# A change to a kernel

A Trainium2 kernel in raw Bass. Each change is traced through the code before it is run; then its result is given, and at the end why.

## The inputs

From the reference program:

~~~python
kernel_name = 'mk_conv_seq_d2_conv_nchw128_9ff37a'
~~~

The reference program's inputs, by name, type and shape:

~~~text
x: float32 [16, 128, 56, 56]
L0_conv_pos_w: float32 [128, 1, 3, 3]
L0_conv_pos_b: float32 [128]
L0_conv_ln1_g: float32 [128]
L0_conv_ln1_b: float32 [128]
L0_conv_qkv_w: float32 [128, 384]
L0_conv_qkv_b: float32 [384]
L0_conv_lepe_w: float32 [128, 1, 5, 5]
L0_conv_lepe_b: float32 [128]
L0_conv_wo_w: float32 [128, 128]
L0_conv_wo_b: float32 [128]
L0_conv_ln2_g: float32 [128]
L0_conv_ln2_b: float32 [128]
L0_conv_mlp_w1: float32 [128, 384]
L0_conv_mlp_b1: float32 [384]
L0_conv_mlp_w2: float32 [384, 128]
L0_conv_mlp_b2: float32 [128]
L1_conv_conv_w: float32 [128, 128, 3, 3]
L1_conv_conv_b: float32 [128]
L1_conv_gn_w: float32 [128]
L1_conv_gn_b: float32 [128]
L1_conv_in_proj_w: float32 [64, 16]
L1_conv_conv1d_w: float32 [32, 1, 4]
L1_conv_conv1d_b: float32 [32]
L1_conv_x_proj_w: float32 [33, 32]
L1_conv_dt_proj_w: float32 [32, 1]
L1_conv_dt_proj_b: float32 [32]
L1_conv_A_log: float32 [32, 16]
L1_conv_D: float32 [32]
L1_conv_out_proj_w: float32 [16, 32]
~~~

## The kernel

This version passes the check below. Parts that the changes do not touch are left out, as marked.

~~~python
from contextlib import ExitStack
import concourse.bass as bass
from concourse import mybir
FP32 = mybir.dt.float32
BF16 = mybir.dt.bfloat16
U32 = mybir.dt.uint32
ALU = mybir.AluOpType
ACT = mybir.ActivationFunctionType
AXX = mybir.AxisListType.X
IMGS, C, H, W = 16, 128, 56, 56
PIX = H * W
NWIN, WS = 7, 8
WPIX = WS * WS
P2 = NWIN * NWIN
STRIP = WS * W
HEADS, HD, TOPK = 4, 32, 4
# ... lines 17 to 23 left out
ONE = 1
# ... lines 25 to 38 left out
def layer0(nc, d, x3_dram, ys_dram):
    ctx = ExitStack()
    with ctx:
        def sb(name, shape, dt=FP32):
            return ctx.enter_context(nc.sbuf_tensor(name, shape, dt))
        sems = []
        def sem(name):
            sems.append(ctx.enter_context(nc.semaphore(name)))
            return sems[-1]
        score = ctx.enter_context(nc.psum_tensor("score", [C, HEADS, 512], FP32))
        turn = ctx.enter_context(nc.psum_tensor("turn", [C, 2 * HEADS, C], FP32))
        upper = [ctx.enter_context(nc.psum_tensor(f"upper{i}", [C, 512], FP32)) for i in range(2)]
        PTAP = 5
        VTAP = LEPE_TAPS - PTAP
        CUTS = (0, 19, 38, H)
        THIRDS = len(CUTS) - 1
        LEPES = VTAP * THIRDS
        EARLY, EACH = 4 * THIRDS, 2
        def taken(p):
            return min(EARLY + EACH * (p + 1), LEPES)
        bank = [score[:, i] for i in range(HEADS)]
        bank += [turn[:, HEADS * i:HEADS * (i + 1)].rearrange("c j m -> c (j m)") for i in range(2)]
        bank += [x[:, :] for x in upper]
        vec = sb("vec", [C, NV])
        ident = sb("ident", [C, C])
        centre = sb("centre", [C, C])
        mean = sb("mean", [C, C])
        wqkv = sb("wqkv", [C, 3 * C])
        wo = sb("wo", [C, C])
        w1 = sb("w1", [C, MLP * C])
        w2 = sb("w2", [C, MLP, C])
        wconv = sb("wconv", [C, 9, C])
        fb = sb("fb", [C, 6])
        fbq = sb("fbq", [C, 1])
        obias = sb("obias", [C, 1])
        epsc = sb("epsc", [C, 1])
        wc1 = sb("wc1", [C, 1])
        wtap = sb("wtap", [C, PTAP, C])
        xpad = sb("xpad", [C, H + 2, W + 2])
        x1 = sb("x1", [C, H, W])
        qs = sb("qs", [C, P2, WPIX])
        kv = sb("kv", [C, P2, 2, WPIX])
        vpad = sb("vpad", [C, H + 4, W + 4])
        oacc = sb("oacc", [C, H, W])
# ... lines 83 to 91 stand in the diff
        lg = sb("lg", [P2, P2])
        mx8 = sb("mx8", [P2, 8])
        ix8 = sb("ix8", [P2, 8], U32)
        ixrow = sb("ixrow", [1, P2 * TOPK], U32)
        nmax = sb("nmax", [C, 2, HEADS])
        prob = sb("prob", [C, 2, HEADS, TOPK * WPIX])
        psums = sb("psums", [C, 2, HEADS])
        rinv = sb("rinv", [C, 2, HEADS])
        SLOTS = 3
        kvsel = sb("kvsel", [C, SLOTS, 2, 2, TOPK * WPIX])
        vT = sb("vT", [2 * WPIX, 2, 2, TOPK // 2, C])
        pT = sb("pT", [2 * WPIX, 2, 2 * HEADS, C])
        hid = sb("hid", [C, 2, MLP, STRIP])
        s_gate = sem("s_gate")
        s_w = sem("s_w")
        s_prep = sem("s_prep")
        s_fb = sem("s_fb")
        s_fold = sem("s_fold")
        s_x = sem("s_x")
        s_pos = sem("s_pos")
        s_cen = sem("s_cen")
        s_sq = sem("s_sq")
        s_var = sem("s_var")
        s_ln = sem("s_ln")
        s_rs = sem("s_rs")
        s_xn = sem("s_xn")
        s_q = sem("s_q")
        s_qk = sem("s_qk")
        s_v = sem("s_v")
        s_xw = sem("s_xw")
        s_qw = sem("s_qw")
        s_qwe = sem("s_qwe")
        s_lg = sem("s_lg")
        s_top = sem("s_top")
        s_ix = sem("s_ix")
        s_kv = [sem(f"s_kv{i}") for i in range(SLOTS)]
        s_kg = [ctx.enter_context(nc.semaphore(f"s_kg{i}")) for i in range(SLOTS)]
        s_s = sem("s_s")
        s_m = sem("s_m")
        s_p = sem("s_p")
        s_ri = sem("s_ri")
        s_pt = sem("s_pt")
        s_pte = sem("s_pte")
        s_vt = sem("s_vt")
        s_vte = sem("s_vte")
        s_o = sem("s_o")
        s_nm = sem("s_nm")
        s_oa = sem("s_oa")
        s_lepe = sem("s_lepe")
        s_wo = sem("s_wo")
        s_x2 = sem("s_x2")
        s_xn2 = sem("s_xn2")
        s_h = sem("s_h")
        s_g = sem("s_g")
        s_y2 = sem("s_y2")
        s_x3 = sem("s_x3")
        s_cv = sem("s_cv")
        s_ys = sem("s_ys")
        s_zero = sem("s_zero")
        s_x3o = sem("s_x3o")
        s_yso = sem("s_yso")
# ... lines 153 to 158 stand in the diff
            return min(2, P2 - 2 * p)
        def rows(p):
            return slice(0, WPIX * wins(p))
        def gathered(b, p, j):
            same = [x for x in range(p % SLOTS, PAIRS, SLOTS) if wins(x) > j]
            return (1 - j) * ONE + 16 * TOPK * (b * len(same) + len([x for x in same if x <= p]))
        PTAPS = [(k // 3 - 1, k % 3 - 1) for k in range(POS_TAPS)]
        HEAD, BETWEEN, CONVS = 4, 3, SN * POS_TAPS
        GROUP = 4
        def places(k):
            first, end = 2 * GROUP * k, min(2 * GROUP * (k + 1), P2)
            return [(r, max(first, NWIN * r) - NWIN * r, min(end, NWIN * r + NWIN) - NWIN * r,
                     max(first, NWIN * r) - first) for r in range(first // NWIN, (end - 1) // NWIN + 1)]
        GROUPS = -(-PAIRS // GROUP)
        MERGES = sum(len(places(k)) for k in range(GROUPS))
        def merges(k):
            return sum(len(places(x)) for x in range(k))
        N_W = 9
        def chosen(engine, w, windows):
            return nc.values_load_multi_w_load_instructions(
                ixrow[0:1, bass.ds(w * TOPK, TOPK * windows)], engines=[engine], min_val=0, max_val=P2 - 1,
                skip_runtime_bounds_check_because="max_index gives places among a row's P2 scores")[1]
        def gathers(eng, kind, b, j):
            def gather(slot, at):
                for t in range(TOPK):
                    eng.dma_start(kvsel[:, slot, j, :, WPIX * t:WPIX * (t + 1)].unsqueeze(1),
                                  kv[:, bass.ds(at[t], 1), :, :]).then_inc((s_kv, s_kg)[j][slot], 16)
            per = 2 * TOPK
            eng.wait_ge(s_vt, ONE + PAIRS * b)
            eng.sem_inc(s_gate, 1)
            at = chosen(kind, 0, 2 * SLOTS)
            for i in range(SLOTS):
                gather(i, at[per * i + TOPK * j:per * (i + 1)])
            with eng.Fori(0, (PAIRS - 1) // SLOTS - 1) as k:
                at = chosen(kind, (k + 1) * 2 * SLOTS, 2 * SLOTS)
                for i in range(SLOTS):
                    eng.wait_ge(s_vt, ONE + b * PAIRS + k * SLOTS + i + 1)
                    gather(i, at[per * i + TOPK * j:per * (i + 1)])
            if j == 0:
                eng.wait_ge(s_vt, ONE + b * PAIRS + PAIRS - SLOTS)
                eng.sem_inc(s_gate, 1)
# ... lines 200 to 202 left out
        def _(sp):
            for dst, src in ((vec, "vecs"), (ident, "ident"), (centre, "centre"), (mean, "mean"),
# ... lines 205 to 216 left out
                with sp.Fori(0, G) as bg:
                    b = bq * G + bg
                    sp.wait_ge(s_top, ONE + 3 * (b + 1))
                    sp.dma_start(ixrow[0:1, :].rearrange("a (p k) -> a p k", k=TOPK), ix8[:, 0:TOPK]
                                 ).then_inc(s_ix, 16)
                    sp.wait_ge(s_ix, ONE + 16 * (b + 1))
                    sp.wait_ge(s_qk, ONE + 3 * SN * (b + 1))
                    sp.sem_inc(s_gate, 1)
                    gathers(sp, mybir.EngineType.SP, b, 0)
                    sp.wait_ge(s_pos, ONE + (b + 2) * POS_TAPS)
                    load((b + 2) % IMGS)
                    sp.wait_ge(s_x3, ONE + SN * (b + 1))
                    sp.dma_start(x3_dram[bass.ds(b, 1)].rearrange("a c (h w) -> c (a h) w", w=W),
                                 x3pad[:, 1:H + 1, 1:W + 1]).then_inc(s_x3o, 16)
            sp.wait_ge(s_x3o, ONE + 16 * IMGS)
            sp.wait_ge(s_x, ONE + 16 * (IMGS + 2))
        @block.gpsimd
        def _(pool):
            for x in sems:
                pool.sem_inc(x, ONE)
            nc.gpsimd.memset(vpad[:, :, :], 0.0)
            nc.gpsimd.memset(ysb[:, :], 0.0)
            nc.gpsimd.memset(epsc[:, :], EPS_LN)
            nc.gpsimd.memset(x3pad[:, :, :], 0.0)
            nc.gpsimd.memset(xpad[:, :, :], 0.0).then_inc(s_zero, 1)
            with pool.Fori(0, NB) as bq:
                with pool.Fori(0, G) as bg:
                    b = bq * G + bg
                    pool.wait_ge(s_ix, ONE + 16 * (b + 1))
                    pool.wait_ge(s_qk, ONE + 3 * SN * (b + 1))
                    pool.sem_inc(s_gate, 1)
                    gathers(pool, mybir.EngineType.Pool, b, 1)
        @block.scalar
        def _(act):
            act.wait_ge(s_zero, ONE + 1)
            act.wait_ge(s_w, ONE + 16 * N_W)
            act.wait_ge(s_fold, ONE + 1)
            for j in range(3):
                nc.scalar.activation(fb[:, j:j + 1], bank[0][:, j:j + 1], ACT.Identity, bias=v("qkv_b", j))
            for j in range(3):
                m = nc.scalar.activation(fb[:, 3 + j:4 + j], bank[0][:, 3 + j:4 + j], ACT.Identity, bias=v("mb1", j))
            m.then_inc(s_fb, 1)
# ... lines 259 to 274 stand in the diff
                if p >= 2:
                    act.wait_ge(s_pt, ONE + n - 1)
                for h in range(HEADS):
                    nc.scalar.activation(prob[rows(p), u, h], score[rows(p), h, 0:TOPK * WPIX], ACT.Exp,
                                         bias=nmax[rows(p), u, h:h + 1], accum_out=psums[rows(p), u, h:h + 1]
                                         ).then_inc(s_p, 1)
            def turned(b, p):
                n, u = b * PAIRS + p, p % 2
                act.wait_ge(s_pt, ONE + n + 1)
                if p >= 2:
                    act.wait_ge(s_o, ONE + n - 1)
                nc.scalar.activation(pT[:, u, :, rows(p)], turn[:, :, rows(p)], ACT.Copy).then_inc(s_pte, 1)
                act.wait_ge(s_vt, ONE + n + 1)
                nc.scalar.activation(vT[:, u, 0:wins(p)].rearrange("k j c m -> k (j c m)"),
                                     bank[6][:, 0:2 * C * wins(p)], ACT.Copy).then_inc(s_vte, 1)
            def project(b, s):
                act.wait_ge(s_q, ONE + b * 3 * SN + 3 * s + 1)
                nc.scalar.activation(qs[:, NWIN * s:NWIN * (s + 1), :].rearrange("c w k -> c (w k)"),
                                     bank[3][:, 0:STRIP], ACT.Identity, bias=fbq[:, 0:1], scale=SCALE
                                     ).then_inc(s_qk, 1)
                mine = slice(NWIN * s, NWIN * (s + 1))
                act.wait_ge(s_q, ONE + b * 3 * SN + 3 * s + 2)
                nc.scalar.activation(kv[:, mine, 0, :], bank[4][:, 0:STRIP].rearrange("c (w k) -> c w k", w=NWIN),
                                     ACT.Identity, bias=fb[:, 1:2]).then_inc(s_qk, 1)
                act.wait_ge(s_q, ONE + b * 3 * SN + 3 * s + 3)
                nc.scalar.activation(kv[:, mine, 1, :], bank[5][:, 0:STRIP].rearrange("c (w k) -> c w k", w=NWIN),
                                     ACT.Copy).then_inc(s_qk, 1)
            def route(b):
                act.wait_ge(s_qw, ONE + 2 * b + 2)
                for j in range(2):
                    nc.scalar.activation(qw[:, j], bank[0][:, j * 64:j * 64 + P2], ACT.Identity,
                                         bias=fb[:, j:j + 1], scale=1.0 / WPIX).then_inc(s_qwe, 1)
            def convolved(b, s):
                act.wait_ge(s_cv, ONE + b * SN + s + 1)
                p = bank[6 + (s + 1) % 2]
                at = s * STRIP
                lo, up = slice(0, 64), slice(64, 128)
                n = STRIP if s < SN - 1 else STRIP - WPIX
                nc.scalar.activation(ysb[lo, at:at + n], p[lo, 0:n], ACT.Identity, bias=v("conv_b", rows=lo))
                if n < STRIP:
                    nc.scalar.activation(ysb[up, 0:WPIX], p[lo, n:STRIP], ACT.Identity,
                                         bias=v("conv_b", rows=lo))
                nc.scalar.activation(ysb[up, WPIX + at:WPIX + at + STRIP], p[up, 0:STRIP], ACT.Identity,
                                     bias=v("conv_b", rows=up)).then_inc(s_ys, 1)
            act.preload_act_table_set("natural_log_exp_and_others")
            for s in range(SN):
                norm(0, s, 0)
                project(0, s)
            route(0)
            with act.Fori(0, NB) as bq:
                with act.Fori(0, G) as bg:
                    b = bq * G + bg
                    for p in range(PAIRS + 1):
                        if p < PAIRS:
# ... lines 329 to 336 stand in the diff
                            if s >= 2:
                                act.wait_ge(s_y2, ONE + b * SN + s - 1)
                            nc.scalar.activation(hid[:, s % 2, j], bank[3 + j][:, 0:STRIP], ACT.Gelu,
                                                 bias=fb[:, 3 + j:4 + j]).then_inc(s_g, 1)
                    act.preload_act_table_set("natural_log_exp_and_others")
                    act.wait_ge(s_yso, ONE + 16 * b)
                    done = 0
                    for s in range(SN):
                        norm(b + 1, s, 0)
                        while (done + 1) * POS_TAPS <= HEAD + 2 * BETWEEN * (s + 1):
                            convolved(b, done)
                            done += 1
                        project(b + 1, s)
                    route(b + 1)
                    for s in range(done, SN):
                        convolved(b, s)
                    act.wait_ge(s_ys, ONE + SN * (b + 1))
                    act.dma_start(ys_dram[bass.ds(bq, 1), :, :, bass.ds(bg, 1), :].rearrange("q j c g p -> c (q j g) p"),
                                  ysb[:, :].rearrange("c (j p) -> c j p", p=CPX)).then_inc(s_yso, 16)
            act.wait_ge(s_yso, ONE + 16 * IMGS)
        @block.vector
        def _(dve):
            dve.wait_ge(s_w, ONE + 16 * N_W)
            dve.wait_ge(s_fold, ONE + 1)
            nc.vector.tensor_scalar(out=wqkv[:, :], in0=wqkv[:, :], scalar1=v("g1"), scalar2=None, op0=ALU.mult)
            nc.vector.tensor_scalar(out=w1[:, :], in0=w1[:, :], scalar1=v("g2"), scalar2=None, op0=ALU.mult)
            nc.vector.tensor_scalar(out=wc1[:, :], in0=v("pos_w", 4), scalar1=1.0, scalar2=None, op0=ALU.add
                                    ).then_inc(s_prep, 1)
            dve.wait_ge(s_fb, ONE + 1)
            nc.vector.tensor_tensor(out=obias[:, :], in0=fb[:, 2:3], in1=v("lepe_b"), op=ALU.add).then_inc(s_prep, 1)
            dve.wait_ge(s_prep, ONE + 2)
            for i in range(PTAP):
                m = nc.vector.tensor_scalar(out=wtap[:, i], in0=ident[:, :], scalar1=v("lepe_w", VTAP + i), scalar2=None,
                                            op0=ALU.mult)
            m.then_inc(s_prep, 1)
            def largest(b, p):
                n, u = b * PAIRS + p, p % 2
                dve.wait_ge(s_s, ONE + n + 1)
                nc.vector.tensor_reduce(out=nmax[rows(p), u], in_=score[rows(p), :, 0:TOPK * WPIX], axis=AXX, op=ALU.max,
                                        negate=True).then_inc(s_m, 1)
            def share(b, p):
                n, u = b * PAIRS + p, p % 2
# ... lines 379 to 381 left out
                for h in range(HEADS):
                    now = prob[rows(p), u, h]
                    m = nc.vector.tensor_scalar(out=now, in0=now, scalar1=rinv[rows(p), u, h:h + 1], scalar2=None,
                                                op0=ALU.mult)
                m.then_inc(s_nm, 1)
            def lepe(b, m, p=None):
# ... lines 388 to 390 left out
                if k == 0:
                    dve.wait_ge(s_wo, ONE + b * SN)
                    nc.vector.tensor_scalar(out=oacc[:, lo:up, :], in0=src, scalar1=v("lepe_w"), scalar2=obias[:, 0:1],
                                            op0=ALU.mult, op1=ALU.add).then_inc(s_lepe, 1)
                else:
# ... lines 396 to 398 left out
                    nc.vector.scalar_tensor_tensor(out=oacc[:, lo:up, :], in0=src, scalar=v("lepe_w", k),
                                                   in1=oacc[:, lo:up, :], op0=ALU.mult, op1=ALU.add).then_inc(s_lepe, 1)
# ... lines 401 to 405 left out
            def merge(b, k):
                dve.wait_ge(s_o, ONE + b * PAIRS + ended(k) + 1)
                dve.wait_ge(s_lepe, ONE + b * LEPES + taken(ended(k) + LAG - 1))
                for r, c0, c1, at in places(k):
                    dst = oacc[:, WS * r:WS * (r + 1), WS * c0:WS * c1].rearrange("c y (w x) -> c w y x", x=WS)
                    nc.vector.tensor_tensor(
                        out=dst, in0=bank[7][:, WPIX * at:WPIX * (at + c1 - c0)].rearrange(
                            "c (w y x) -> c w y x", y=WS, x=WS), in1=dst, op=ALU.add).then_inc(s_oa, 1)
            def positions(b, n):
                if n == 0:
                    dve.wait_ge(s_x, ONE + 16 * (b + 1))
                    dve.wait_ge(s_x2, ONE + SN * b)
                    nc.vector.tensor_scalar(out=x1[:, :, :], in0=xpad[:, 1:H + 1, 1:W + 1], scalar1=wc1[:, 0:1],
                                            scalar2=v("pos_b"), op0=ALU.mult, op1=ALU.add).then_inc(s_pos, 1)
                else:
# ... lines 421 to 423 left out
                    nc.vector.scalar_tensor_tensor(
                        out=x1[:, :, :], in0=xpad[:, 1 + dy:1 + dy + H, 1 + dx:1 + dx + W],
                        scalar=v("pos_w", k), in1=x1[:, :, :], op0=ALU.mult, op1=ALU.add).then_inc(s_pos, 1)
            def by_window(ap):
                return ap.rearrange("c (y w x) -> c w y x", y=WS, w=NWIN)
            def normalise(b, s):
                dve.wait_ge(s_rs, ONE + b * 2 * SN + s + 1)
# ... lines 431 to 435 left out
                nc.vector.tensor_tensor(out=xn[:, s % 2].rearrange("c w (y x) -> c w y x", y=WS),
                                        in0=by_window(bank[s % 2][:, 0:STRIP]), in1=by_window(rstd[:, s % 2]),
                                        op=ALU.mult).then_inc(s_xn, 1)
            def sums(b, s):
                dve.wait_ge(s_xn, ONE + b * SN + s + 1)
# ... lines 441 to 449 left out
            def front(b):
# ... lines 451 to 455 left out
                image_of_values(b, SN - 1)
                dve.wait_ge(s_v, ONE + SN * (b + 1))
                for m in range(THIRDS):
                    lepe(b, m)
                dve.wait_ge(s_lg, ONE + b + 1)
                nc.vector.tensor_copy(lg[:, :], bank[0][0:P2, 128:128 + P2]).then_inc(s_top, 1)
                dve.wait_ge(s_top, ONE + 3 * b + 1)
                dve.sem_inc(s_gate, 1)
                nc.vector.max(out=mx8[:, :], in_=lg[:, :]).then_inc(s_top, 1)
                dve.wait_ge(s_top, ONE + 3 * b + 2)
                dve.wait_ge(s_ix, ONE + 16 * b)
                dve.sem_inc(s_gate, 1)
                nc.vector.max_index(out=ix8[:, :], in_max=mx8[:, :], in_values=lg[:, :]).then_inc(s_top, 1)
                for m in range(THIRDS, EARLY):
                    lepe(b, m)
            for n in range(POS_TAPS):
                positions(0, n)
            front(0)
            with dve.Fori(0, NB) as bq:
                with dve.Fori(0, G) as bg:
                    b = bq * G + bg
                    for p in range(PAIRS + LAG):
                        for k in range(GROUPS):
                            if ended(k) + LAG == p:
                                merge(b, k)
                        if 1 <= p <= PAIRS:
                            share(b, p - 1)
                        if p < PAIRS:
                            largest(b, p)
                        for m in range(taken(p - 1), taken(p)):
                            lepe(b, m, p)
                    dve.wait_ge(s_x3o, ONE + 16 * b)
                    dve.wait_ge(s_cv, ONE + SN * b)
                    def second(s):
                        return x3pad[:, 1 + WS * s:1 + WS * (s + 1), 1:W + 1]
                    def strip(ap):
                        return ap.rearrange("c (y x) -> c y x", x=W)
                    def residual(s):
                        dve.wait_ge(s_wo, ONE + b * SN + s + 1)
                        nc.vector.scalar_tensor_tensor(out=second(s), in0=strip(bank[6 + s % 2][:, 0:STRIP]),
                                                       scalar=v("wo_b"), in1=x1[:, WS * s:WS * (s + 1), :],
# ... lines 497 to 508 stand in the diff
                        positions(b + 1, s + 1)
                        dve.wait_ge(s_y2, ONE + b * SN + s + 1)
                        dve.wait_ge(s_x2, ONE + b * SN + s + 1)
                        nc.vector.scalar_tensor_tensor(out=second(s), in0=strip(bank[6 + s % 2][:, 0:STRIP]),
                                                       scalar=v("mb2"), in1=second(s), op0=ALU.add, op1=ALU.add
                                                       ).then_inc(s_x3, 1)
                    positions(b + 1, POS_TAPS - 1)
                    front(b + 1)
        @block.tensor
        def _(pe):
            pe.wait_ge(s_w, ONE + 16 * N_W)
            for j in range(3):
                nc.tensor.matmul(bank[0][:, j:j + 1], wqkv[:, j * C:(j + 1) * C], v("b1"), start=True, stop=True)
            for j in range(3):
                m = nc.tensor.matmul(bank[0][:, 3 + j:4 + j], w1[:, j * C:(j + 1) * C], v("b2"), start=True, stop=True)
            m.then_inc(s_fold, 1)
            pe.wait_ge(s_fb, ONE + 1)
            pe.wait_ge(s_prep, ONE + 3)
            def strip_of(t, s):
                return t[:, WS * s:WS * (s + 1), :].rearrange("c y x -> c (y x)")
# ... lines 529 to 547 stand in the diff
                x_s = xn[:, s % 2].rearrange("c w k -> c (w k)")
                for j in range(3):
                    if s == 0:
                        pe.wait_ge(s_g, ONE + b * MLP * SN)
                    else:
                        pe.wait_ge(s_qk, ONE + b * 3 * SN + 3 * (s - 1) + j + 1)
                    nc.tensor.matmul(bank[3 + j][:, 0:STRIP], wqkv[:, j * C:(j + 1) * C], x_s,
                                     start=True, stop=True).then_inc(s_q, 1)
            def means(b):
                pe.wait_ge(s_xw, ONE + SN * (b + 1))
                for j in range(2):
                    nc.tensor.matmul(bank[0][:, 64 * j:64 * j + P2], wqkv[:, j * C:(j + 1) * C], xw[:, :],
                                     start=True, stop=True).then_inc(s_qw, 1)
            def logits(b):
                pe.wait_ge(s_qwe, ONE + 2 * b + 2)
                nc.tensor.matmul(bank[0][0:P2, 128:128 + P2], qw[:, 0], qw[:, 1], start=True, stop=True
                                 ).then_inc(s_lg, 1)
            def taps(b, first, end):
                for i in range(first, end):
                    s, k = divmod(i, POS_TAPS)
                    dy, dx = PTAPS[k]
                    if k == 0:
                        pe.wait_ge(s_x3, ONE + b * SN + (SN - 1 if s == 0 else SN))
                        if s >= 2:
                            pe.wait_ge(s_ys, ONE + b * SN + s - 1)
                    m = nc.tensor.matmul(bank[6 + (s + 1) % 2][:, 0:STRIP], wconv[:, k],
                                         x3pad[:, 1 + WS * s + dy:1 + WS * (s + 1) + dy, 1 + dx:1 + dx + W],
                                         start=(k == 0), stop=(k == POS_TAPS - 1))
                    if k == POS_TAPS - 1:
                        m.then_inc(s_cv, 1)
            pe.wait_ge(s_pos, ONE + POS_TAPS)
            for s in range(SN):
                cen(0, s, 0)
                var(0, s, 0)
                qkv(0, s)
            means(0)
            logits(0)
            with pe.Fori(0, NB) as bq:
                with pe.Fori(0, G) as bg:
                    b = bq * G + bg
                    def scores(p):
                        n, slot = b * PAIRS + p, p % SLOTS
# ... lines 590 to 611 left out
                    def values(p):
# ... lines 613 to 616 left out
                        for j in range(wins(p)):
                            for c in range(2):
                                m = nc.tensor.transpose(bank[6][:, C * (2 * j + c):C * (2 * j + c + 1)],
                                                        kvsel[:, slot, j, 1, C * c:C * (c + 1)], ident[:, :])
                        m.then_inc(s_vt, 1)
                    def attend(p):
                        n, u = b * PAIRS + p, p % 2
                        pe.wait_ge(s_vte, ONE + n + 1)
                        for j in range(wins(p)):
                            w = 2 * (p % GROUP) + j
                            for c in range(2):
                                for h in range(HEADS):
                                    head = slice(HD * h, HD * (h + 1))
                                    m = nc.tensor.matmul(bank[7][head, WPIX * w:WPIX * (w + 1)], vT[:, u, j, c, head],
                                                         pT[:, u, 2 * h + c, WPIX * j:WPIX * (j + 1)],
                                                         start=False, stop=(c == 1), skip_group_check=True)
                        m.then_inc(s_o, 1)
                    def convolve(p):
                        k, step = divmod(p, GROUP)
                        steps = min(GROUP, PAIRS - GROUP * k)
                        if step == 0:
                            pe.wait_ge(s_oa, ONE + b * MERGES + merges(k))
                        for i in range(PTAP):
                            if (i + 1) * steps // (PTAP + 1) != step:
                                continue
                            dy, dx = divmod(VTAP + i, 5)
                            for x, (r, c0, c1, at) in enumerate(places(k)):
                                nc.tensor.matmul(
                                    bank[7][:, WPIX * at:WPIX * (at + c1 - c0)], wtap[:, i],
                                    vpad[:, WS * r + dy:WS * (r + 1) + dy, WS * c0 + dx:WS * c1 + dx].rearrange(
                                        "c y (w x) -> c w y x", x=WS), start=(i == 0 and x == 0), stop=False,
                                    skip_group_check=True)
                    pe.wait_ge(s_qk, ONE + 3 * SN * (b + 1))
                    pe.wait_ge(s_v, ONE + SN * (b + 1))
                    pe.wait_ge(s_ys, ONE + SN * b)
                    pe.sem_inc(s_gate, 1)
                    for p in range(PAIRS + 2):
                        if p < PAIRS:
                            scores(p)
                        if 1 <= p <= PAIRS:
                            transposes(p - 1)
                            values(p - 1)
                        if p >= 2:
                            convolve(p - 2)
                            attend(p - 2)
                    def project(s):
                        if s >= 2:
                            pe.wait_ge(s_x2, ONE + b * SN + s - 1)
                        nc.tensor.matmul(bank[6 + s % 2][:, 0:STRIP], wo[:, :], strip_of(oacc, s),
                                         start=True, stop=True).then_inc(s_wo, 1)
                    pe.wait_ge(s_oa, ONE + MERGES * (b + 1))
                    pe.wait_ge(s_lepe, ONE + LEPES * (b + 1))
# ... lines 669 to 685 stand in the diff
                    hidden(0)
                    for s in range(SN):
                        if s + 1 < SN:
                            hidden(s + 1)
                        pe.wait_ge(s_g, ONE + b * MLP * SN + (s + 1) * MLP)
                        if s >= 2:
                            pe.wait_ge(s_x3, ONE + b * SN + s - 1)
                        for j in range(MLP):
                            m = nc.tensor.matmul(bank[6 + s % 2][:, 0:STRIP], w2[:, j], hid[:, s % 2, j],
                                                 start=(j == 0), stop=(j == MLP - 1))
                        m.then_inc(s_y2, 1)
                    at = HEAD
                    taps(b, 0, at)
                    pe.wait_ge(s_pos, ONE + POS_TAPS * (b + 2))
                    for s in range(SN):
                        cen(b + 1, s, 0)
                        taps(b, at, at + BETWEEN)
                        var(b + 1, s, 0)
                        taps(b, at + BETWEEN, at + 2 * BETWEEN)
                        qkv(b + 1, s)
                        at += 2 * BETWEEN
                    taps(b, at, at + 2)
                    means(b + 1)
                    taps(b, at + 2, at + 4)
                    logits(b + 1)
                    taps(b, at + 4, CONVS)
def sequences(nc, d, ys_dram, xr_dram):
    ctx = ExitStack()
    with ctx:
        def sb(name, shape, dt=FP32):
            return ctx.enter_context(nc.sbuf_tensor("b_" + name, shape, dt))
        def bank(name):
            return ctx.enter_context(nc.psum_tensor("b_" + name, [C, 512], FP32))
        sems = []
        def sem(name):
            sems.append(ctx.enter_context(nc.semaphore("b_" + name)))
            return sems[-1]
        NCH = NB * CHUNKS
        HT = TOK // 2
        MH = C // 2
        UNITS, PAIRS, Q = DI, DI // 2, 4
# ... lines 727 to 730 left out
        ub = [bank(f"ub{i}") for i in range(3)]
        db = [bank(f"db{i}") for i in range(2)]
        misc = bank("misc")
# ... lines 734 to 882 left out
        def _(pool):
            for x in reversed(sems):
                pool.sem_inc(x, ONE)
            def inputs(n, par):
# ... lines 887 to 889 left out
                nc.gpsimd.tensor_tensor(out=uu[:, :], in0=dt[:, :], in1=xc[:, par].rearrange("c m t -> c (m t)"),
                                        op=ALU.mult).then_inc(s_u, 1)
# ... lines 892 to 901 left out
            def products(n, par, j):
# ... lines 903 to 906 left out
                nc.gpsimd.tensor_tensor(out=now, in0=now, in1=cn[:, par, :].unsqueeze(1).broadcast_to([C, 2, HT]),
                                        op=ALU.mult).then_inc(s_pm, 1)
# ... lines 909 to 928 left out
        def _(act):
# ... lines 930 to 947 left out
            nc.scalar.activation(negA[:, :], ub[1][:, 256:288], ACT.Exp).then_inc(s_p2, 1)
            act.wait_ge(s_p2, ONE + 2)
            nc.scalar.activation(negA[:, :], negA[:, :], ACT.Copy, scale=-1.0).then_inc(s_p2, 1)
# ... lines 951 to 959 left out
            def convolved(n, par):
                for h in range(2):
# ... lines 962 to 964 left out
                    nc.scalar.activation(xc[:, par, :, h:T:2],
                                         (misc, db[0])[h][:, :].rearrange("c (q m) -> c m q", m=C),
                                         ACT.Silu, bias=vp[:, 0:1]).then_inc(s_xe, 1)
# ... lines 968 to 977 left out
            def stepped(n, h):
# ... lines 979 to 981 left out
                nc.scalar.activation(pre[:, HT * h:HT * (h + 1)], misc[:, :], ACT.Identity, bias=vp[:, 1:2]
                                     ).then_inc(s_pre, 1)
            def softplus(n, k):
# ... lines 985 to 988 left out
                elif k == 1:
                    act.wait_ge(s_el, ONE + 3 * n + 1)
                    nc.scalar.activation(sp_[:, :], sp_[:, :], ACT.Exp, scale=-1.0).then_inc(s_el, 1)
                else:
                    act.wait_ge(s_el, ONE + 3 * n + 2)
                    nc.scalar.activation(sp_[:, :], sp_[:, :], ACT.Ln, bias=1.0).then_inc(s_el, 1)
# ... lines 995 to 1006 left out
            def decay(n, k):
# ... lines 1008 to 1011 left out
                nc.scalar.activation(later(dA[:, k % DEEP, :]), later(db[k % 2][:, :]), ACT.Exp,
                                     scale=negA[:, 8 * q + e:8 * q + e + 1]).then_inc(s_a, 1)
# ... lines 1014 to 1096 left out
        def _(dve):
# ... lines 1098 to 1101 left out
            nc.vector.tensor_tensor(out=xpdt[:, :], in0=xpdt[:, :], in1=dtw[:, :], op=ALU.mult).then_inc(s_p1, 1)
            for i in range(5):
                nc.vector.tensor_tensor(out=new(wtap[:, i]), in0=old(taps[:, i]), in1=old(wx[:, :]), op=ALU.mult)
# ... lines 1105 to 1107 left out
            nc.vector.tensor_scalar(out=diag_d[:, :], in0=ident[:, :], scalar1=vp[:, 2:3], scalar2=None, op0=ALU.mult
# ... lines 1109 to 1113 left out
            def gate(n, par):
# ... lines 1115 to 1118 left out
                nc.vector.tensor_tensor(out=ym[:, :, :].rearrange("c t m -> c m t"),
                                        in0=acc[:, :].rearrange("c (m t) -> c m t", t=T), in1=zs[:, par], op=ALU.mult
                                        ).then_inc(s_ym, 1)
            def states_in(n, par, k):
# ... lines 1123 to 1126 left out
                nc.vector.tensor_tensor(out=here[:, :], in0=here[:, :], in1=bn[:, (par + k // UNITS) % 3, :], op=ALU.mult
                                        ).then_inc(s_bk, 1)
            def recur(n, par, k):
# ... lines 1130 to 1133 left out
                nc.vector.tensor_tensor_scan(hh[:, k // 2 % PDEEP, HT * (k % 2):HT * (k % 2 + 1)], dA[:, k % DEEP, :],
                                             ub[(UNITS * par + k) % 3][:, :], 0.0, ALU.mult, ALU.add
# ... lines 1136 to 1151 left out
        def _(pe):
# ... lines 1153 to 1189 left out
            def gates(n, h):
                if h == 1:
                    pe.wait_ge(s_xe, ONE + 2 * n + 1)
                elif not is_first(n):
# ... lines 1194 to 1248 left out
            def project(n, part, free, value):
                if part == 0:
                    pe.wait_ge(s_ym, ONE + n + 1)
                    pe.wait_ge(free, value)
                for t in range(4 * part, 4 * part + 4):
                    m = nc.tensor.matmul(misc[:, G * K * t:G * K * (t + 1)], ym[:, t, :], wout[:, :],
                                         start=True, stop=True)
                if part == 1:
                    m.then_inc(s_o, 1)
# ... lines 1258 to 1277 left out
            def body(n, par):
                first, more = is_first(n), before_end(n, 1)
                nxt = (par + 1) % 3
                for s in range(UNITS):
# ... lines 1282 to 1315 left out
                    if s in (12, 13) and not first:
                        if more:
                            project(n - 1, s - 12, s_pre, ONE + 2 * n + 4)
                        else:
                            project(n - 1, s - 12, s_bn, ONE + 2 * n + 2)
# ... lines 1321 to 1334 left out
            for part in range(2):
                project(NCH - 1, part, s_oe, ONE + NCH - 1)
def normalise(nc, d, x3_dram, xr_dram, out):
    ctx = ExitStack()
    with ctx:
        def sb(name, shape, dt=FP32):
            return ctx.enter_context(nc.sbuf_tensor("c_" + name, shape, dt))
# ... lines 1342 to 1346 left out
        S = 2
# ... lines 1348 to 1366 left out
        s_ln = sem("ln")
# ... lines 1368 to 1413 left out
        def _(act):
# ... lines 1415 to 1420 left out
            def body(b, q, g, u):
                act.preload_act_table_set("natural_log_exp_and_others")
                act.wait_ge(s_m, ONE + 2 * b + 2)
                nc.scalar.activation(rs[:, u], var[:, u], ACT.Ln, bias=eps[:, 0:1], scale=-1.0).then_inc(s_ln, 1)
                act.wait_ge(s_ln, ONE + 2 * b + 1)
                nc.scalar.activation(rs[:, u], rs[:, u], ACT.Exp, scale=-0.5).then_inc(s_ln, 1)
                act.wait_ge(s_sc, ONE + 3 * b + 3)
                act.wait_ge(s_out[u], ONE + 32 * (2 * q + g // 2 + 1))
                nc.scalar.activation(res[:, u, :], xr[:, u, :], ACT.Silu, bias=shift[:, u], scale=sc[:, u]
# ... lines 1430 to 1435 left out
        def _(dve):
            dve.wait_ge(s_w, ONE + 16 * N_W)
            nc.vector.memset(eps[:, :], EPS_GN)
            def body(b, q, g, u):
                dve.wait_ge(s_x[u], ONE + 16 * LOADS * (2 * q + g // 2 + 1))
                for j in range(7):
                    nc.vector.bn_stats(out=stats[:, u, j, :], in_=xr[:, u, STRIP * j:STRIP * (j + 1)]
# ... lines 1443 to 1447 left out
                nc.vector.scalar_tensor_tensor(out=mv[:, u, 1:2], in0=mv[:, u, 0:1], scalar=mv[:, u, 0:1],
                                               in1=mv[:, u, 1:2], op0=ALU.mult, op1=ALU.add).then_inc(s_st, 1)
# ... lines 1450 to 1452 left out
                nc.vector.scalar_tensor_tensor(out=var[:, u], in0=msq[:, u, 0:1], scalar=msq[:, u, 0:1],
                                               in1=msq[:, u, 1:2], op0=ALU.mult, op1=ALU.subtract,
                                               ).then_inc(s_m, 1)
                dve.wait_ge(s_ln, ONE + 2 * b + 2)
                nc.vector.tensor_tensor(out=sc[:, u], in0=rs[:, u], in1=v("gn_w"), op=ALU.mult).then_inc(s_sc, 1)
                dve.wait_ge(s_sc, ONE + 3 * b + 1)
                nc.vector.tensor_tensor(out=shift[:, u], in0=msq[:, u, 0:1], in1=sc[:, u], op=ALU.mult
# ... lines 1460 to 1475 left out
def kernel(**inputs):
# ... lines 1477 to 1525 left out
    data = {
        "x": a["x"], "vecs": vecs, "ident": eye,
        "centre": (eye - f32(1.0 / C)).astype(f32), "mean": np.full((C, C), 1.0 / C, f32),
# ... lines 1529 to 1545 left out
~~~

## The check

Each version is built for the chip and then run in the instruction-level simulator with its race detector on. The run must end, and the outputs must be finite and agree with the reference within bounds. A version can fail by a data race, a semaphore race, a deadlock, NaN or inf, wrong values, a read of memory that it has not written, or a refusal by the build. The simulator fills memory that was never written with NaN and refuses most reads of bytes that still belong to an earlier tile.

## Change 1, to the kernel above

~~~diff
--- before.py
+++ after.py
@@ -83,9 +83,9 @@
         xn2 = sb("xn2", [C, P2, WPIX])
         x3pad = sb("x3pad", [C, H + 2, W + 2])
         ysb = sb("ysb", [C, SPX])
-        sq = sb("sq", [C, 2, STRIP])
-        lnv = sb("lnv", [C, STRIP])
-        rstd = sb("rstd", [C, 2, STRIP])
+        sq = sb("sq", [C, 3, STRIP])
+        lnv = sb("lnv", [C, 2, STRIP])
+        rstd = sb("rstd", [C, 3, STRIP])
         xn = sb("xn", [C, 2, NWIN, WPIX])
         xw = sb("xw", [C, P2])
         qw = sb("qw", [C, 2, P2])
@@ -153,6 +153,12 @@
         def v(name, i=0, n=1, rows=slice(None)):
             at = _V[name][0] + i
             return vec[rows, at:at + n]
+        def deep(second):
+            return 3 if second else 2
+        def centred(s, second):
+            return bank[(0, 1, 5)[s % 3] if second else s % 2][:, 0:STRIP]
+        def spread(s, second):
+            return bank[(2, 3)[s % 2] if second else 2][:, 0:STRIP]
         SN = NWIN
         PAIRS = (P2 + 1) // 2
         def wins(p):
@@ -259,16 +265,20 @@
             act.wait_ge(s_fb, ONE + 1)
             nc.scalar.activation(fbq[:, :], fb[:, 0:1], ACT.Copy, scale=SCALE).then_inc(s_fb, 1)
             act.wait_ge(s_fb, ONE + 2)
+            def square(b, s, second):
+                act.wait_ge(s_cen, ONE + b * 2 * SN + s + SN * second + 1)
+                nc.scalar.activation(sq[:, s % deep(second)], centred(s, second), ACT.Square).then_inc(s_sq, 1)
+            def scale(b, s, second):
+                n = b * 2 * SN + s + SN * second + 1
+                act.wait_ge(s_var, ONE + n)
+                nc.scalar.activation(lnv[:, s % 2], spread(s, second), ACT.Ln, bias=epsc[:, 0:1]).then_inc(s_ln, 1)
+                act.wait_ge(s_ln, ONE + n)
+                if s >= deep(second):
+                    act.wait_ge(s_xn2 if second else s_xn, ONE + b * SN + s - deep(second) + 1)
+                nc.scalar.activation(rstd[:, s % deep(second)], lnv[:, s % 2], ACT.Exp, scale=-0.5).then_inc(s_rs, 1)
             def norm(b, s, second):
-                n = b * 2 * SN + s + SN * second + 1
-                act.wait_ge(s_cen, ONE + n)
-                nc.scalar.activation(sq[:, s % 2], bank[s % 2][:, 0:STRIP], ACT.Square).then_inc(s_sq, 1)
-                act.wait_ge(s_var, ONE + n)
-                nc.scalar.activation(lnv[:, :], bank[2][:, 0:STRIP], ACT.Ln, bias=epsc[:, 0:1]).then_inc(s_ln, 1)
-                act.wait_ge(s_ln, ONE + n)
-                if s >= 2:
-                    act.wait_ge(s_xn2 if second else s_xn, b * SN + s - 1)
-                nc.scalar.activation(rstd[:, s % 2], lnv[:, :], ACT.Exp, scale=-0.5).then_inc(s_rs, 1)
+                square(b, s, second)
+                scale(b, s, second)
             def weights(b, p):
                 n, u = b * PAIRS + p, p % 2
                 act.wait_ge(s_m, ONE + n + 1)
@@ -329,8 +339,12 @@
                             weights(b, p)
                         if p >= 1:
                             turned(b, p - 1)
+                    square(b, 0, 1)
+                    square(b, 1, 1)
                     for s in range(SN):
-                        norm(b, s, 1)
+                        if s + 2 < SN:
+                            square(b, s + 2, 1)
+                        scale(b, s, 1)
                     for s in range(SN):
                         for j in range(MLP):
                             act.wait_ge(s_h, ONE + b * MLP * SN + s * MLP + j + 1)
@@ -497,12 +511,13 @@
                                                        op0=ALU.add, op1=ALU.add).then_inc(s_x2, 1)
                     residual(0)
                     residual(1)
+                    residual(2)
                     for s in range(SN):
-                        if s + 2 < SN:
-                            residual(s + 2)
+                        if s + 3 < SN:
+                            residual(s + 3)
                         dve.wait_ge(s_rs, ONE + b * 2 * SN + SN + s + 1)
                         nc.vector.tensor_tensor(out=xn2[:, NWIN * s:NWIN * (s + 1), :].rearrange("c w k -> c (w k)"),
-                                                in0=bank[s % 2][:, 0:STRIP], in1=rstd[:, s % 2], op=ALU.mult
+                                                in0=centred(s, True), in1=rstd[:, s % 3], op=ALU.mult
                                                 ).then_inc(s_xn2, 1)
                     positions(b + 1, 0)
                     for s in range(SN):
@@ -529,19 +544,22 @@
             def cen(b, s, second):
                 if second:
                     pe.wait_ge(s_x2, ONE + b * SN + s + 1)
-                    if s >= 2:
-                        pe.wait_ge(s_xn2, ONE + b * SN + s - 1)
+                    if s >= 3:
+                        pe.wait_ge(s_xn2, ONE + b * SN + s - 2)
                     x = x3pad[:, 1 + WS * s:1 + WS * (s + 1), 1:W + 1]
                 else:
                     if s >= 2:
                         pe.wait_ge(s_xn, ONE + b * SN + s - 1)
                     x = x1[:, WS * s:WS * (s + 1), :]
-                nc.tensor.matmul(bank[s % 2][:, 0:STRIP], centre[:, :], x, start=True, stop=True).then_inc(s_cen, 1)
+                nc.tensor.matmul(centred(s, second), centre[:, :], x, start=True, stop=True).then_inc(s_cen, 1)
             def var(b, s, second):
                 n = b * 2 * SN + SN * second + s
                 pe.wait_ge(s_sq, ONE + n + 1)
-                pe.wait_ge(s_ln, ONE + n)
-                nc.tensor.matmul(bank[2][:, 0:STRIP], mean[:, :], sq[:, s % 2], start=True, stop=True
+                if second and s >= 1:
+                    pe.wait_ge(s_ln, ONE + n - 1)
+                else:
+                    pe.wait_ge(s_ln, ONE + n)
+                nc.tensor.matmul(spread(s, second), mean[:, :], sq[:, s % deep(second)], start=True, stop=True
                                  ).then_inc(s_var, 1)
             def qkv(b, s):
                 pe.wait_ge(s_xn, ONE + b * SN + s + 1)
@@ -669,17 +687,23 @@
                     project(0)
                     project(1)
                     cen(b, 0, 1)
+                    project(2)
+                    cen(b, 1, 1)
                     for s in range(SN):
+                        if s + 3 < SN:
+                            project(s + 3)
                         if s + 2 < SN:
-                            project(s + 2)
-                        if s + 1 < SN:
-                            cen(b, s + 1, 1)
+                            cen(b, s + 2, 1)
                         var(b, s, 1)
                     def hidden(s):
                         pe.wait_ge(s_xn2, ONE + b * SN + s + 1)
                         for j in range(MLP):
                             if s >= 1:
                                 pe.wait_ge(s_g, ONE + b * MLP * SN + (s - 1) * MLP + j + 1)
+                            elif j == 0:
+                                pe.wait_ge(s_ln, ONE + b * 2 * SN + 2 * SN - 1)
+                            elif j == 2:
+                                pe.wait_ge(s_xn2, ONE + b * SN + SN - 1)
                             nc.tensor.matmul(bank[3 + j][:, 0:STRIP], w1[:, j * C:(j + 1) * C],
                                              xn2[:, NWIN * s:NWIN * (s + 1), :].rearrange("c w k -> c (w k)"),
                                              start=True, stop=True).then_inc(s_h, 1)
~~~

### Trace

1. Hunks in order.
 - `sq` goes from 2 to 3 strips, `lnv` from 1 to 2, `rstd` from 2 to 3.
 - New helpers: `deep`, `centred` (second norm on banks 0, 1, 5) and `spread` (second norm on banks 2, 3).
 - `norm` splits into `square` (s_cen, s_sq) and `scale` (s_var, s_ln, s_xn or s_xn2, s_rs). The slot wait gains `ONE`.
 - The ACT second-norm loop runs squares two strips ahead.
 - DVE runs residuals three ahead; xn2 reads `centred(s, True)` and `rstd[:, s % 3]`.
 - PE `cen` waits s_xn2 from s=3. `var` waits one s_ln less for second strips s>=1.
 - PE loop: projects three ahead, cen two ahead. `hidden(0)` gains waits before j=0 and j=2.

2. Space. Growth is 3 × 448 × 4 = 5376 bytes per partition, so a sum is worthwhile.
 - Weights through `wtap`: 13824. xpad 13456, x1 12544, qs 12544, kv 25088, vpad 14400, oacc 12544: 104400.
 - xn2 12544, x3pad 13456, and ysb (at least 3200 columns by `WPIX + at + STRIP`) 12800: 143200.
 - Old sq, lnv, rstd and xn: 12544, giving 155744. The small routing tiles bring 157376.
 - prob 8192 and its statistics 96, kvsel 12288, vT 4096, pT 8192, hid 10752: 200992, plus about 160 for small columns.
 - With growth: about 206530, plus `vec`. The names seen in `vec` come to about 50 columns, 200 bytes.
 - The Trainium skill's SBUF page gives about 208 KiB usable, 212992 bytes. Some 6 KB remain. NV and SPX are on unprinted lines, but nothing printed exceeds the limit.

3. Bank map. `score` is [C, 4, 512] fp32, banks 0 to 3; `turn` is two banks, 4 and 5; `upper` is 6 and 7. `centred` and `spread` take 448 fp32 columns, inside one bank. SBUF and PSUM operand shapes are as before; `lnv[:, s % 2]` is [C, 448].

4. Is bank 5 still in use by attention when `cen(b, 2, 1)` writes it? Its reader is `turned`, the pT copy of `turn[:, :, rows(p)]`, followed on ACT by the vT copy that increments s_vte. `attend(24)` on PE waits `s_vte, ONE + n + 1` before the second norm begins, and the skill describes ScalarE as strict FIFO. Closed. For bank 3, first written by `var(b, 1, 1)`, the readers are `largest` (s_m to `weights`) and the Exp in `weights`, which precedes that same vT copy on ACT. The same s_vte wait covers both.

5. Reuse among the centred banks. Strips 0..6 use 0, 1, 5, 0, 1, 5, 0. At s=3, `cen` waits s_xn2 >= ONE+7b+1: xn2(0), the last reader of bank 0, is done. At s=6 it waits +4: xn2(3) is done. The ACT square of the old strip precedes xn2 through s_sq, var, s_ln and s_rs. Square(s+2) beside xn2(s) touches a different bank of the three. No PSUM collision.

6. Reuse among the spread banks. In `var`, n = 14b+7+s. At s=0, s_ln >= ONE+n: all first-norm Ln finished. At s=1, ONE+n-1 asks for the same count, and bank 3 has no earlier Ln. At s=2 the wait is 14b+8, so Ln(0) is done and bank 2 is free. At s=6 it is 14b+12, Ln(4) done. That is exactly the previous strip of the same parity.

7. `sq` slots. `square(s + 2)` writes slot (s+2)%3 = (s-1)%3, last read by var(s-1). `scale(s-1)`, earlier on ACT, waited `s_var, ONE + n` for that matmul. Squares 0 and 1 at the start overwrite slots whose var was waited on in the first norm. For image b+1, `scale(6)` has waited for the last second var.

8. `lnv`. Writer Ln(s+2) and reader Exp(s) share slot s%2, both on ACT; `act.wait_ge(s_ln, ONE + n)` stands between each Ln and its own Exp, and the one for Ln(s+1), which is issued after Exp(s), also covers Exp(s)'s read before Ln(s+2) writes. Safe.

9. `rstd`. Second: slot s%3, and at s=3 the wait is ONE+7b+1, xn2(0) read; at s=6, +4, xn2(3) read. First: slot s%2, wait ONE+7b+s-1, so normalise(s-2) is done; `project(s-1)` on ACT needs s_q, which needs s_xn past s-1, so the stricter count is already met and cannot stall. From second to first of b+1: does scale overwrite slot 0 under xn2(6)? ACT first waits every s_h, and `hidden(6)` waits s_xn2 >= ONE+7b+7. Closed. The same chain frees slots 1 and 2.

10. Deadlock, walked through.
 - PE: project 0, 1, cen 0 (x2>=1), project 2 (x2>=1), cen 1 (x2>=2). DVE residuals 0, 1, 2 need only those projects.
 - Trip s=0: project 3 (x2>=2), cen 2 (x2>=3), var 0. ACT squares 0, 1, 2, then scale 0 gets var 0. DVE residual 3, then xn2 0.
 - Trip s=1: project 4 (x2>=3), cen 3 (x2>=4, xn2>=1), var 1. ACT square 3 then scale 1.
 - Trip s=3: project 6 (x2>=5), cen 5 (x2>=6, xn2>=3). xn2(2) needs scale 2, which comes before square 5 on ACT. DVE residual 5 ran in its trip 2 on project 5.
 - Trip s=4: cen 6 (x2>=7, xn2>=4). Residual 6 and xn2(3) need project 6 and var 3, both issued in trip 3. ACT scale 3 precedes square 6.
 - Trips 5 and 6 issue only var 5 and 6, needing Ln 3 and Ln 4. No cycle.

11. `hidden(0)`. j=0 writes bank 3: s_ln >= ONE+14b+13, so Ln(5), its last reader, is done. j=1 writes bank 4, untouched by the norm. j=2 writes bank 5: s_xn2 >= ONE+7b+6, xn2(5) done. All vars are issued by then, so these waits end. `hidden(s>=1)` waits on s_g.

12. Next image. `cen(b+1, 0, 0)` on bank 0 and the next strip on bank 1 come after PE waited s_xn2 for strip 6. `var(b+1, 0, 0)` on bank 2 waits for all Ln. `qkv` on banks 3 to 5 waits for all s_g at s=0.

13. Banks 6 and 7: project(s) waits s_x2 >= 7b+s-1, residual(s-2) read it. Residual(s+3) running earlier writes x3pad rows of another strip, after the s_x3o and s_cv waits.

14. Semaphores. s_sq, s_ln and s_rs are incremented by ACT alone, s_cen and s_var by PE, s_x2 and s_xn2 by DVE, always in strip order, so each threshold names one increment. Names: `scale` and `square` are defined before `norm` is called, and the DVE's local `second` does not affect `centred(s, True)`.

15. Weighing. No fault found. The riskiest new access is the second norm's use of bank 5, closed at its start by attend's s_vte wait, and at its end by `pe.wait_ge(s_xn2, ONE + b * SN + SN - 1)`. Residual doubt is the unprinted part of `normalise` and `sums`, and the space of `vec`. The forecast is a pass.

Verdict before the run: it passes the check (chance of passing: 90 in 100).

### Result

The version passed the check. It also gave the right result on a Trainium2 chip.

## Why change 1 passed

A near version failed with a data race:

~~~text
PsumBankConflict: PSUM bank conflict (core 0): Activation READ(turn) and the earlier PE WRITE(turn) both use PSUM bank 4, partitions 0-31, and nothing orders them: the earlier instruction is PE instruction #1018 and engine Activation is only synchronized with PE instructions through #1015.
Prior Instruction I-4519 :  PE Matmult out=[dt.float32@turn_set:[[1024, 128], [1, 448]]] in=[dt.float32@xn2_set:[[3136, 128], [1, 448]], dt.float32@w1_set+128:[[384, 128], [1, 128]]] start_tensor_calc=True stop_tensor_calc=True tile_size=(128, 128) tile_position=(0, 0)  update:S[s_h]++1
[cut]
~~~

From that version to this one:

~~~diff
--- before.py
+++ after.py
@@ -157,7 +157,7 @@
             return 3 if second else 2
         def centred(s, second):
-            return bank[(0, 1, 3)[s % 3] if second else s % 2][:, 0:STRIP]
+            return bank[(0, 1, 5)[s % 3] if second else s % 2][:, 0:STRIP]
         def spread(s, second):
-            return bank[(2, 4)[s % 2] if second else 2][:, 0:STRIP]
+            return bank[(2, 3)[s % 2] if second else 2][:, 0:STRIP]
         SN = NWIN
         PAIRS = (P2 + 1) // 2
@@ -701,4 +701,8 @@
                             if s >= 1:
                                 pe.wait_ge(s_g, ONE + b * MLP * SN + (s - 1) * MLP + j + 1)
+                            elif j == 0:
+                                pe.wait_ge(s_ln, ONE + b * 2 * SN + 2 * SN - 1)
+                            elif j == 2:
+                                pe.wait_ge(s_xn2, ONE + b * SN + SN - 1)
                             nc.tensor.matmul(bank[3 + j][:, 0:STRIP], w1[:, j * C:(j + 1) * C],
                                              xn2[:, NWIN * s:NWIN * (s + 1), :].rearrange("c w k -> c (w k)"),
~~~

Attention's banks are reused by the second norm and then by the MLP. `centred` takes banks 0, 1, 5 and `spread` banks 2, 3, while `hidden(0)` writes banks 3, 4, 5. Without more, it waits only for xn2(0), and PE's own progress proves the Ln reads only through Ln(4), from the `s_ln` wait of `var(b, 6, 1)`, and the xn2 reads only through xn2(3), from the `s_xn2` wait of `cen(b, 6, 1)`.

Two waits close this for banks 3 and 5. Before j=0, `s_ln` must reach ONE+14b+13: 14b earlier Ln, seven of the first norm, six of the second. So Ln(5), bank 3's last reader, is done. Before j=2, `s_xn2` must reach ONE+7b+6, so xn2(5) has read bank 5. Bank 4 (j=1) is no longer touched by the norm.

The near version had `(2, 4)` in `spread` and neither wait. Its message names PE #1018, a matmul of `xn2_set` and `w1_set+128` updating `s_h`: that is `hidden(0)` with j=1 on bank 4. The Activation read is likely Ln(5) of `spread(5, True)`. ACT is synchronised through #1015, which fits `var(b, 5, 1)`, with var 6 and j=0 between.

The rule comes from the message and the Trainium skill's PSUM page: two engines on one bank and quadrant need ordering. Bank 3 in the near version, centre strip 5 against j=0, looks equally open; no run shows it.

The trace in hindsight. The forecast was right. Step 11 decided it: it recounts both new waits in `hidden(0)`, to Ln(5) and xn2(5), and notes that bank 4 is "untouched by the norm". Steps 5 and 6 supply the rotation that makes those counts sufficient. One phrase of step 14 is too strong: Pool also adds `ONE` to each of the semaphores it lists at the start, so none of these is incremented by one engine alone; every threshold on them includes that `ONE`, and Pool's adds are ordered before these engines' own increments (ACT first waits for `s_zero`, PE and DVE for ACT's `s_fb`), so its conclusion stands. The space sum of step 2 recounts to 206528 bytes before `vec`. Its remainder rested on left-out NV and SPX; the build's success settles that there is room. Step 15's doubt about the unprinted parts of `normalise` and `sums` is settled for the simulator by the pass and for the chip only so far as the right result there shows.

To carry over. When a pipelined phase takes over PSUM banks that the next phase writes first, find for each bank its last reader and the wait, in the next phase's first trip or before it, that covers that reader; later trips' waits do not cover that first write.
